# A change to a kernel

A Trainium2 kernel in raw Bass for eight cores. Each change is traced through the code before it is run; then its result is given, and at the end why.

## The inputs

From the reference program:

~~~python
kernel_name = 'mk_sandwich_d1_jaxref_1024_8fa582'
~~~

The reference program's inputs, by name, type and shape, before any split over the cores:

~~~text
L0_attn_x: float32 [8, 4096, 1024]
L0_ffn_slot_init: float32 [64, 1024]
L0_ffn_w1: float32 [2048, 512]
L0_ffn_b1: float32 [512]
L0_ffn_w2: float32 [512, 64]
L0_ffn_b2: float32 [64]
L0_ffn_tau: float32 [1]
L0_ffn_Wih: float32 [3072, 1024]
L0_ffn_Whh: float32 [3072, 1024]
L0_ffn_bih: float32 [3072]
L0_ffn_bhh: float32 [3072]
L0_ffn_wq: float32 [1024, 256]
L0_ffn_bq: float32 [256]
L0_ffn_wk: float32 [1024, 256]
L0_ffn_bk: float32 [256]
L0_ffn_wv: float32 [1024, 1024]
L0_ffn_bv: float32 [1024]
L0_ffn_ln_g: float32 [1024]
L0_ffn_ln_b: float32 [1024]
L0_ffn_wvp: float32 [1024, 1024]
L0_ffn_bvp: float32 [1024]
L0_ffn_wo: float32 [1024, 1024]
L0_ffn_bo: float32 [1024]
~~~

## The kernel

This version passes the check below. Parts that the changes do not touch are left out, as marked.

~~~python
import numpy as np
import ml_dtypes
import concourse.bass as bass
import concourse.mybir as mybir
from concourse.bass_utils import run_bass_kernel_spmd
from contextlib import ExitStack
F32 = mybir.dt.float32
BF16 = mybir.dt.bfloat16
AF = mybir.ActivationFunctionType
OP = mybir.AluOpType
AX = mybir.AxisListType.X
P = 128
NT = 32
NP = NT // 2
D = 1024
H = 512
NS = 64
DQ = 256
# ... lines 19 to 29 stand in the diff
        self.count = 0
        self.ops = []
        self.reached = {}
    def _need(self, need):
        out = []
        for tok in need:
            if tok is None:
                continue
            sem, val = tok
            if self.reached.get(id(sem), 0) < val:
                self.reached[id(sem)] = val
                out.append(tok)
        return out
    def put(self, fn, *need):
        w = self._need(need)
        self.count += 1
        self.ops.append((w, fn, self.sem, 1))
        return (self.sem, self.count)
    def quiet(self, fn, *need):
        self.ops.append((self._need(need), fn, None, 0))
    def dma(self, sem, fn, *need):
        self.ops.append((self._need(need), fn, sem, 16))
        return (sem, 16)
    def wait(self, *need):
        self.ops.append((self._need(need), None, None, 0))
    def play(self, eng):
        for waits, fn, sem, inc in self.ops:
            for s, v in waits:
                eng.wait_ge(s, v)
            if fn is None:
                continue
            ins = fn(eng)
            if sem is not None:
                ins.then_inc(sem, inc)
def _build():
    nc = bass.Bass("TRN2", target_bir_lowering=False)
    def din(name, shp, dt=F32):
        return nc.dram_tensor(name, shp, dt, kind="ExternalInput").ap()
    x_d = din("x", [NT * P, D])
    out_d = nc.dram_tensor("out", [NT * P, D], F32, kind="ExternalOutput").ap()
# ... lines 70 to 76 stand in the diff
    spk_d = din("slotP", [P, H])
    whh_d = din("whh", [3, P, 8 * D])
    wmid_d = din("wmid", [NCHUNK, P, D])
    bih_d = din("bih", [3 * D])
    bhh_d = din("bhh", [3 * D])
    bqk_d = din("bqk", [P, 4])
    bv_d = din("bv", [D])
    lng_d = din("ln_g", [D])
# ... lines 85 to 90 stand in the diff
    x_r = x_d.rearrange("(j p) c -> p j c", p=P)
    out_r = out_d.rearrange("(j p) c -> p j c", p=P)
    def row(ap, n, parts):
        return ap.rearrange("(o j) -> o j", o=1).broadcast_to((parts, n))
    es = ExitStack()
    with es:
        sbt = lambda name, shp, dt=F32: es.enter_context(nc.sbuf_tensor(name, shp, dt))
        nsem = [0]
        def sem(name):
            nsem[0] += 1
            return es.enter_context(nc.semaphore(f"{name}_{nsem[0]}"))
        PE, DV, AC, PO = (Lane(sem(n)) for n in ("pe", "dv", "ac", "po"))
        SP = Lane(None)
        sb_x = sbt("sb_x", [P, NT * D])
        cmat = sbt("cmat", [P, 4 * P], BF16)
        c_e2 = sbt("ce2", [P, NT])
        c_ps = sbt("cps", [P, P])
        alpha = sbt("alpha", [P, NT * NS], BF16)
        gh = sbt("gh", [P, 3 * H])
        sT = sbt("sT", [P, 8 * NS], BF16)
        w2 = sbt("w2_s", [P, 4 * NS], BF16)
        b2b = sbt("b2b", [P, NS])
        mv = sbt("mv", [P, NT * 2])
        nm = sbt("nm", [P, NT])
        r1 = sbt("r1", [P, NT])
        sq = sbt("sqs", [P, NT])
# ... lines 117 to 132 stand in the diff
        R0 = es.enter_context(nc.psum_tensor("R0", [P, D], F32))
        R1 = es.enter_context(nc.psum_tensor("R1", [P, D], F32))
        R2 = es.enter_context(nc.psum_tensor("R2", [P, D], F32))
        R3 = es.enter_context(nc.psum_tensor("R3", [P, D], F32))
        RR = [R0, R1, R2, R3]
        SI = R2[:, 0:H]
        XB = R2[:, H:D].bitcast(BF16)
        BA = R3[:, 0:H]
        BB = R3[:, H:D]
# ... lines 142 to 160 stand in the diff
            return x1b[:, (j % NX1) * D:(j % NX1 + 1) * D]
        def x3s(j):
            return x3b[:, (j % NX3) * D:(j % NX3 + 1) * D]
        xTv = xT[:].rearrange("p (c t k) -> p c t k", t=2, k=P)
        kc = SP.dma(sem("c"), lambda s: s.dma_start(out=cmat[:], in_=cmat_d))
        xin = {}
        def load_x(a, n, *need):
            k = SP.dma(sem("x"), lambda s: s.dma_start(
                out=sb_x[:, a * D:(a + n) * D].rearrange("p (j c) -> p j c", c=D),
                in_=x_r[:, a:a + n, :]), *need)
# ... lines 171 to 240 stand in the diff
            if j >= 2:
                for h in range(2):
                    PE.quiet(lambda e, h=h: e.matmul(R[:, h * H:(h + 1) * H], upr, x1s(j - 2)[:, h * H:(h + 1) * H],
                                                     start=False, stop=False, skip_group_check=True),
                             kx1[j - 2], kx2[j - 2], kq[j - 2])
            if j >= 1:
                for h in range(2):
                    PE.quiet(lambda e, h=h: e.matmul(R[:, h * H:(h + 1) * H], one, x1s(j - 1)[:, h * H:(h + 1) * H],
                                                     start=(j == 1), stop=False, skip_group_check=True),
                             kx1[j - 1], kc)
            PE.quiet(lambda e: e.matmul(R[:, 0:H], tri, x1s(j)[:, 0:H], start=(j == 0), stop=True,
                                        skip_group_check=True), kx1[j], kc)
            kC[j] = PE.put(lambda e: e.matmul(R[:, H:D], tri, x1s(j)[:, H:D], start=(j == 0), stop=True,
                                              skip_group_check=True))
        def sq_c(j):
            kq[j] = AC.put(lambda a: a.activation(junk[:], RR[j % 2][:], AF.Square, scale=1.0 / 32.0,
                                                  accum_out=sq[:, j:j + 1]), kC[j], tt.get("junk"))
            tt["junk"] = kq[j]
        def scale2(j):
            t = PO.put(lambda g: g.tensor_tensor(s2[:, j:j + 1], sq[:, j:j + 1], c_e2[:, j:j + 1], op=OP.add),
                       kq[j], ke2)
            ks2[j] = PO.put(lambda g: g.tensor_tensor(s2[:, j:j + 1], s2[:, j:j + 1], half[:, 0:1], op=OP.pow), t)
        def make_x2(j):
            kx2[j] = DV.put(lambda v: v.scalar_tensor_tensor(xs(j), RR[j % 2][:], s2[:, j:j + 1], xs(j),
                                                             op0=OP.mult, op1=OP.add), ks2[j], kx1[j])
        def sq_x(j):
            kv[j] = AC.put(lambda a: a.activation(junk[:], xs(j), AF.Square, bias=nm[:, j:j + 1],
                                                  accum_out=vr[:, j:j + 1]), kx2[j], tt.get("junk"))
            tt["junk"] = kv[j]
        def make_x3(j):
            t = PO.put(lambda g: g.tensor_scalar(r3[:, j:j + 1], vr[:, j:j + 1], 1.0 / D, EPS,
                                                 op0=OP.mult, op1=OP.add), kv[j])
            t = PO.put(lambda g: g.tensor_tensor(r3[:, j:j + 1], r3[:, j:j + 1], half[:, 0:1], op=OP.pow), t)
            kx3[j] = PO.put(lambda g: g.tensor_scalar(x3s(j), xs(j), nm[:, j:j + 1], r3[:, j:j + 1],
                                                      op0=OP.add, op1=OP.mult),
                            t, kx2[j], ksi.get(j - NX3), kT.get(j - NX3))
        def trans(j):
            for dc in range(8):
                fn = lambda e, dc=dc: e.transpose(XB[:, dc * P:(dc + 1) * P],
                                                  x3s(j)[:, dc * P:(dc + 1) * P], eye)
                if dc < 7:
                    PE.quiet(fn, kx3[j], kxT.get(j - 1))
                else:
                    kT[j] = PE.put(fn)
# ... lines 285 to 308 stand in the diff
                    fn = lambda e, t2=t2, jc=jc: e.matmul(
                        BA[:, t2 * NS:(t2 + 1) * NS], htb[:, jc * 2 * P + t2 * P:jc * 2 * P + (t2 + 1) * P],
                        w2[:, jc * NS:(jc + 1) * NS], start=(t2 == 0 and jc == 0), stop=(jc == 3),
                        skip_group_check=True)
# ... lines 313 to 352 stand in the diff
                                               alpha[:, j * NS:(j + 1) * NS], start=(j == 0 and dc == 0),
                                               stop=(j == NT - 1), skip_group_check=True)
                if dc < 7:
                    PE.quiet(fn, kal[j], kx3[j])
                else:
                    ksi[j] = PE.put(fn)
        kgh = {}
        def gate_h(g, bank, *need):
            for dc in range(8):
# ... lines 362 to 368 stand in the diff
                    else:
                        PE.quiet(fn, kwh[g], kst, *need)
# ... lines 371 to 474 stand in the diff
        bvpt = sbm("bvpt", [P, H])
        gt = sbm("gt", [P, H])
        bt = sbm("bt", [P, H])
        bot = sbm("bot", [P, D])
        aT = sbm("aT", [P, NP * P], BF16)
        siT = sbm("siT", [P, H], BF16)
        snb = sbm("snb", [P, H], BF16)
        snT = sbm("snT", [P, 8 * NS], BF16)
# ... lines 483 to 489 stand in the diff
        bqk = sbm("bqk_s", [P, 4])
        ebd = sbm("ebd", [P, P], BF16)
        ebT = sbm("ebT", [P, P], BF16)
# ... lines 493 to 521 stand in the diff
                s = src[h * H:(h + 1) * H] if n == H else src
                ks.append(SP.dma(sem(name), lambda e, h=h, s=s: e.dma_start(
                    out=dst[h * NS:(h + 1) * NS, :], in_=row(s, n, NS)), *after_ab))
            return ks
        kspk = SP.dma(sem("spk"), lambda e: e.dma_start(out=spk[:], in_=spk_d), *after_ab)
        kbin = bias2("bin", bihn, bih_d[2 * D:3 * D])
        kbv = bias2("bv", bvt, bv_d)
        kbqk = SP.dma(sem("bqk"), lambda e: e.dma_start(out=bqk[:], in_=bqk_d), *after_ab)
        DN = R1[:, 0:NS]
        for j in range(NT):
            fn = lambda e, j=j: e.matmul(DN, one, alpha[:, j * NS:(j + 1) * NS], start=(j == 0), stop=(j == NT - 1))
            if j < NT - 1:
                PE.quiet(fn, kal[j], kx2[NT - 1])
            else:
                kdn = PE.put(fn, kal[j])
        t = DV.put(lambda v: v.tensor_scalar(dnr[:], DN, 1e-8, None, op0=OP.add), kdn, *after_ab)
        t = DV.put(lambda v: v.reciprocal(dnr[:], dnr[:]), t)
        ksiT = DV.put(lambda v: v.tensor_tensor(
            siT[:].rearrange("p (c s) -> p c s", s=NS), SI.rearrange("p (c s) -> p c s", s=NS),
# ... lines 541 to 554 stand in the diff
                    fn = lambda e, dc=dc, h=h: e.matmul(
                        bank[h * NS:(h + 1) * NS, :], lhs[:, dc * NS:(dc + 1) * NS],
                        wch(c0 + dc)[:, h * H:(h + 1) * H], start=(dc == 0), stop=(dc == 7),
                        skip_group_check=True)
# ... lines 559 to 565 stand in the diff
        feed(8)
        pr = gh[:, 0:H]
        pz = gh[:, H:D]
        hn = gh[:, D:D + H]
        t = DV.put(lambda v: v.tensor_tensor(pr, G_R, pr, op=OP.add), kr, kgh[0])
# ... lines 571 to 577 stand in the diff
        kaT = {}
        def alpha_t(q):
            PT = R0[:, H:D].bitcast(BF16)
            for k in range(4):
                fn = lambda e, k=k: e.transpose(PT[:, k * P:(k + 1) * P],
                                                alpha[:, (4 * q + k) * P:(4 * q + k + 1) * P], eye)
                if k < 3:
                    PE.quiet(fn, kal[8 * q + 7], kx2[NT - 2], kaT.get(q - 1))
                else:
                    t = PE.put(fn)
            kaT[q] = AC.put(lambda a: a.activation(aT[:, 4 * q * P:4 * (q + 1) * P], PT[:, 0:4 * P], AF.Identity),
# ... lines 589 to 591 left out
        kn = proj(G_N, siT, 16, ksiT, kx2[NT - 2])
# ... lines 593 to 597 left out
        ksn = DV.put(lambda v: v.scalar_tensor_tensor(snb[:], pr, 0.5, hn, op0=OP.mult, op1=OP.add), t, *after_ab)
        t = DV.put(lambda v: v.scalar_tensor_tensor(hn, pr, 0.5, hn, op0=OP.mult, op1=OP.add), ksn)
        kspb = DV.put(lambda v: v.tensor_tensor(pz, hn, bvt[:], op=OP.add), t, *kbv)
        def turn(dst, src, ksrc, dup=1):
# ... lines 602 to 611 left out
            return tt["xb"]
        tt["xb"] = kxT[NT - 1]
        ksnT = turn(snT, snb, ksn)
        QK = R0[:, 0:H]
        for m in range(4):
            for dc in range(8):
                c = 24 + dc // 2
                o = (dc % 2) * H + m * P
                fn = lambda e, m=m, dc=dc, c=c, o=o: e.matmul(
                    QK[:, m * NS:(m + 1) * NS], wch(c)[:, o:o + P], snT[:, dc * NS:(dc + 1) * NS],
                    start=(m == 0 and dc == 0), stop=(dc == 7), skip_group_check=True)
# ... lines 623 to 629 stand in the diff
            tq = DV.put(lambda v, k=kc2: v.tensor_scalar(
                qd[:, k * P:(k + 1) * P].rearrange("p (u s) -> p u s", s=NS),
                QK[:, k * NS:(k + 1) * NS].unsqueeze(1).broadcast_to((P, 2, NS)), bqk[:, k:k + 1], 1.0 / 16.0,
                op0=OP.add, op1=OP.mult), kqk, kbqk)
            tk = DV.put(lambda v, k=kc2: v.tensor_scalar(
                kTs[:, k * NS:(k + 1) * NS], QK[:, (2 + k) * NS:(3 + k) * NS], bqk[:, 2 + k:3 + k], None,
                op0=OP.add), kqk, kbqk)
# ... lines 637 to 646 left out
        for h in range(2):
            te = AC.put(lambda a, h=h: a.activation(
                ebd[h * NS:(h + 1) * NS, h * NS:(h + 1) * NS], SC[h * NS:(h + 1) * NS, :], AF.Exp,
                bias=sm[h * NS:(h + 1) * NS, 1:2], accum_out=sm[h * NS:(h + 1) * NS, 2:3]), t, kebd)
# ... lines 651 to 661 left out
        kbo = bias2("bo", bot, bo_d, D)
# ... lines 663 to 679 left out
        kynT = turn(siT, snb, kyn)
        ksv = proj(BA, siT, 36, kynT, kvb)
        feed(4)
        ksvb = DV.put(lambda v: v.tensor_tensor(vb[:], BA, bvpt[:], op=OP.add), ksv, *kbvp)
        ksvT = turn(svT, vb, ksvb, dup=2)
        S2 = R0
        for dc in range(8):
            for h in range(2):
                fn = lambda e, dc=dc, h=h: e.matmul(
                    S2[:, h * H:(h + 1) * H], svT[:, dc * P:(dc + 1) * P], wch(44 + dc)[:, h * H:(h + 1) * H],
                    start=(dc == 0), stop=(dc == 7))
# ... lines 691 to 701 stand in the diff
            if j < NT:
                R = RR[j % 4]
                r = (j % 2) * NS
                for h in range(2):
                    fn = lambda e, h=h, R=R, r=r, j=j: e.matmul(
                        R[:, h * H:(h + 1) * H], aT[r:r + NS, (j // 2) * P:(j // 2 + 1) * P],
                        svd[r:r + NS, h * H:(h + 1) * H], start=True, stop=True)
                    if h == 0:
                        PE.quiet(fn, ksvd, kaT[j // 8], kf.get(j - 4))
# ... lines 711 to 713 left out
                t = AC.put(lambda a, R=R, j=j: a.activation(junk2[:], R[:], AF.Square, scale=1.0 / 32.0,
                                                            accum_out=sq[:, j:j + 1]),
# ... lines 716 to 723 left out
                sout.append(SP.dma(sem("out"), lambda s, j=j: s.dma_start(out=out_r[:, j, :], in_=xs(j)), kf[j]))
        SP.wait(*sout)
# ... lines 726 to 728 left out
        def _(s):
            SP.play(s)
        @blk.gpsimd
        def _(g):
            PO.play(g)
        @blk.vector
        def _(v):
            DV.play(v)
        @blk.scalar
        def _(a):
            AC.play(a)
        @blk.tensor
        def _(e):
# ... lines 742 to 753 left out
def kernel(**inputs):
# ... lines 755 to 759 left out
    pm = lambda w: np.ascontiguousarray(w.reshape(-1, P, w.shape[1]).transpose(1, 0, 2).reshape(P, -1))
    wihT = f["Wih"].T
    whhT = f["Whh"].T
    wqk = np.concatenate([f["wq"], f["wk"]], axis=1)
    wmid = np.concatenate(
        [_chunks(np.ascontiguousarray(wihT[:, g * D:(g + 1) * D])) for g in range(3)]
        + [wqk.reshape(4, 2, P, H).transpose(0, 2, 1, 3).reshape(4, P, D)]
# ... lines 767 to 773 stand in the diff
        "wmid": np.ascontiguousarray(wmid),
        "bih": f["bih"], "bhh": f["bhh"],
        "bqk": np.ascontiguousarray(np.concatenate([f["bq"].reshape(2, P), f["bk"].reshape(2, P)]).T),
        "bv": f["bv"], "ln_g": f["ln_g"], "ln_b": f["ln_b"], "bvp": f["bvp"], "bo": f["bo"],
        "c_mat": cm, "c_e2": e2, "c_ps": ps,
    }
    in_maps = [dict(shared, x=np.ascontiguousarray(x[c])) for c in range(NCORES)]
    res = run_bass_kernel_spmd(nc, in_maps, core_ids=list(range(NCORES)))
    return np.stack([r["out"] for r in res.results], axis=0)
~~~

## The check

Each version is built for the chip and then run in the instruction-level simulator with its race detector on. The run must end, and the outputs must be finite and agree with the reference within bounds. A version can fail by a data race, a semaphore race, a deadlock, NaN or inf, wrong values, a read of memory that it has not written, or a refusal by the build. The simulator fills memory that was never written with NaN and refuses most reads of bytes that still belong to an earlier tile. The race detector takes semaphore waits and drains, with what follows from them, as order. Queue order serves between TensorE's matmuls and transposes, except in the row-tile case below; on another engine it does not order a compute instruction's write after an earlier compute instruction's read, whatever the distance. It also counts as data races, when nothing orders them, two engines on one PSUM bank and 32-partition quadrant, reads included; two matmuls from different row tiles of one tiling mode into one bank and quadrant; and two Pool instructions in which different Q7 cores both read or both write the same 16 partitions, the cores being counted from each operand's start partition. A wait on an engine's compute instruction covers its earlier compute instructions. Most reads of SBUF or PSUM bytes last written under another tensor's name are refused, padding included.

## Change 1, to the kernel above

~~~diff
--- before.py
+++ after.py
@@ -19,11 +19,21 @@
 EPS = 1e-5
 NCORES = 8
 NX1 = 5
-NX3 = 6
-NW = 12
-NSTG = 3
+NX3 = 10
+NW = 6
+NMID = 9
+NSL = NW + NMID
 NCHUNK = 52
-PRE = NW
+BY_TILE = ("stats", "make_x1", "cumsum", "sq_c", "scale2", "make_x2", "sq_x", "make_x3", "trans",
+           "evac_t", "slot_in")
+ORDER = [
+    ("cumsum", 2), ("make_x1", 3), ("slot_in", -10), ("evac_t", -2), ("trans", -1), ("sq_c", 2),
+    ("make_x2", 1), ("make_x3", 0), ("evac_t", -1), ("sq_x", 1), ("scale2", 2), ("logits", -2),
+    ("stats", 7), ("slot_in", -9), ("top", -2), ("cumsum", 3), ("make_x1", 4), ("sq_c", 3),
+    ("hidden_b", -1), ("shift", -2), ("make_x2", 2), ("exps", -3), ("hidden_a", -1), ("stats", 8),
+    ("gelu_b", -1), ("scale2", 3), ("sq_x", 2), ("make_x3", 1), ("gelu_a", -1), ("trans", 0),
+    ("weigh", -3),
+]
 class Lane:
     def __init__(self, sem):
         self.sem = sem
@@ -70,7 +80,7 @@
     w1a_d = din("w1a", [P, 8 * H])
     w1b_d = din("w1b", [P, 8 * H])
     w2_d = din("w2", [P, 4 * NS])
-    b1_d = din("b1", [P, 4])
+    b1_d = din("b1", [H])
     b2_d = din("b2", [NS])
     tau_d = din("tau", [1])
     st_d = din("slotT", [P, 8 * NS])
@@ -85,6 +95,7 @@
     lnb_d = din("ln_b", [D])
     bvp_d = din("bvp", [D])
     bo_d = din("bo", [D])
+    wbf_d = nc.dram_tensor("wbf", [NCHUNK, P, D], BF16, kind="Internal").ap()
     cmat_d = din("c_mat", [P, 4 * P], BF16)
     ce2_d = din("c_e2", [P, NT])
     cps_d = din("c_ps", [P, P])
@@ -117,16 +128,13 @@
         s2 = sbt("s2", [P, NT])
         vr = sbt("vr", [P, NT])
         r3 = sbt("r3", [P, NT])
-        half = sbt("half", [P, 2])
+        half = sbt("half", [P, 4])
         tmp = sbt("tmp", [P, 8])
-        m1 = sbt("m1", [P, 1])
         smT = sbt("smT", [P, 8], BF16)
         smf = sbt("smf", [P, 8])
-        cT = sbt("cT", [P, 4])
-        b1s = sbt("b1s", [P, 4])
+        crow = sbt("crow", [P, H], BF16)
         tau = sbt("tau_s", [P, 1])
-        it4 = sbt("it4", [P, 1])
-        nit4 = sbt("nit4", [P, 1])
+        itau = sbt("itau", [P, 1])
         bn6 = sbt("bn6", [P, 24])
         wsl = sbt("wsl", [P, NW * D], BF16)
         tri, upr, one, eye = (cmat[:, k * P:(k + 1) * P] for k in range(4))
@@ -142,19 +150,22 @@
         ea = ExitStack()
         sba = lambda name, shp, dt=F32: ea.enter_context(nc.sbuf_tensor(name, shp, dt))
         x1b = sba("x1b", [P, NX1 * D], BF16)
+        w1a = sba("w1a_s", [P, 8 * H], BF16)
         junk = sba("junk", [P, D], BF16)
-        w1a = sba("w1a_s", [P, 8 * H], BF16)
         xT = sba("xT", [P, 8 * 2 * P], BF16)
         htb = sba("htb", [P, 4 * 2 * P], BF16)
         x3b = sba("x3b_s", [P, NX3 * D], BF16)
-        Lb = sba("Lb", [P, 2 * NS])
-        tb = sba("tb", [P, 2 * NS])
-        ab = sba("ab", [P, 2 * NS])
-        m8 = sba("m8", [P, 16])
-        nb = sba("nb", [P, 2])
-        zb = sba("zb", [P, 2])
-        rz = sba("rz", [P, 2])
-        w1b = wsl[:, 8 * D:8 * D + 8 * H]
+        Lb = sba("Lb", [P, 2 * 4 * NS])
+        db = sba("db", [P, 4 * NS])
+        eb = sba("eb", [P, 4 * NS])
+        mk = sba("mk", [P, 4 * NS])
+        m8 = sba("m8", [P, 2 * 32])
+        zb = sba("zb", [P, 4])
+        rz = sba("rz", [P, 4])
+        w1b = x3b[:, 6 * D:6 * D + 8 * H]
+        b1r = Lb[0:NS, 0:H]
+        whhs = sb_x[:, 20 * D:32 * D].bitcast(BF16)
+        bihs = sb_x[:, 16 * D:17 * D]
         def xs(j):
             return sb_x[:, j * D:(j + 1) * D]
         def x1s(j):
@@ -171,70 +182,62 @@
             for j in range(a, a + n):
                 xin[j] = k
         load_x(0, 1)
+        load_x(1, 1)
         ke2 = SP.dma(sem("e2"), lambda s: s.dma_start(out=c_e2[:], in_=ce2_d))
-        load_x(1, 1)
-        kb1 = SP.dma(sem("b1"), lambda s: s.dma_start(out=b1s[:], in_=b1_d))
+        load_x(2, 2)
         ktau = SP.dma(sem("tau"), lambda s: s.dma_start(out=tau[:], in_=row(tau_d, 1, P)))
+        kb1 = SP.dma(sem("b1"), lambda s: s.dma_start(out=b1r, in_=row(b1_d, H, NS)))
         kb2 = SP.dma(sem("b2"), lambda s: s.dma_start(out=b2b[:], in_=row(b2_d, NS, P)))
-        load_x(2, 2)
-        load_x(4, 4)
-        load_x(8, 4)
+        for a in range(4, 16, 4):
+            load_x(a, 4)
         kps = SP.dma(sem("ps"), lambda s: s.dma_start(out=c_ps[:], in_=cps_d))
-        kbh = []
+        kbh, kbi = [], []
         for g in range(3):
             for h in range(2):
-                kbh.append(SP.dma(sem("bh"), lambda s, g=g, h=h: s.dma_start(
+                kbh.append(AC.dma(sem("bh"), lambda a, g=g, h=h: a.dma_start(
                     out=gh[h * NS:(h + 1) * NS, g * H:(g + 1) * H],
                     in_=row(bhh_d[g * D + h * H:g * D + (h + 1) * H], H, NS))))
-        kbi = []
         for g in range(2):
             for h in range(2):
-                kbi.append(SP.dma(sem("bi"), lambda s, g=g, h=h: s.dma_start(
-                    out=sb_x[h * NS:(h + 1) * NS, 31 * D + g * H:31 * D + (g + 1) * H],
+                kbi.append(AC.dma(sem("bi"), lambda a, g=g, h=h: a.dma_start(
+                    out=bihs[h * NS:(h + 1) * NS, g * H:(g + 1) * H],
                     in_=row(bih_d[g * D + h * H:g * D + (h + 1) * H], H, NS))))
-        for a in range(12, 28, 4):
-            load_x(a, 4)
         def gdma(name, out, in_, *need):
             return PO.dma(sem(name), lambda g: g.dma_start(out=out, in_=in_), *need)
+        khalf = PO.put(lambda g: g.memset(half[:], -0.5))
+        kcz = PO.put(lambda g: g.memset(crow[:], 0.0))
         kst = gdma("st", sT[:], st_d)
+        kw1a = gdma("w1a", w1a[:], w1a_d, xin[3])
         kw1b = gdma("w1b", w1b, w1b_d)
-        kw1a = gdma("w1a", w1a[:], w1a_d)
         kw2 = gdma("w2", w2[:], w2_d)
-        wslg = wsl[:, 0:8 * D]
-        kwh = {0: gdma("whh", wslg, whh_d[0])}
-        khalf = PO.put(lambda g: g.memset(half[:], -0.5))
+        kwh = {g: gdma("whh", whhs[:, 8 * g * D:8 * (g + 1) * D], whh_d[g]) for g in range(2)}
         t = DV.put(lambda v: v.tensor_reduce(smf[:], sT[:].rearrange("p (c s) -> p c s", s=NS),
                                              axis=AX, op=OP.add), kst)
         ksm = DV.put(lambda v: v.tensor_scalar(smT[:], smf[:], 1.0 / NS, None, op0=OP.mult), t)
-        t = DV.put(lambda v: v.tensor_reduce(tmp[:, 0:1], tau[:], axis=AX, op=OP.max,
-                                             apply_absolute_value=True), ktau)
-        t = DV.put(lambda v: v.tensor_scalar(tmp[:, 1:2], tmp[:, 0:1], 0.1, None, op0=OP.add), t)
-        t = DV.put(lambda v: v.reciprocal(tmp[:, 2:3], tmp[:, 1:2]), t)
-        kit = DV.put(lambda v: v.tensor_scalar(it4[:], tmp[:, 2:3], 0.25, None, op0=OP.mult), t)
-        knit = DV.put(lambda v: v.tensor_scalar(nit4[:], tmp[:, 2:3], -0.25, None, op0=OP.mult), t)
-        kgb = PO.put(lambda g: g.tensor_tensor(gh[:, 0:D], gh[:, 0:D], xs(31), op=OP.add), *kbh, *kbi)
-        load_x(28, 4, kgb)
         kst1, kr1, kx1, kC, kq, ks2, kx2, kv, kr3, kx3 = ({} for _ in range(10))
-        kT, kxT, khA, khB, kg, kL, kLe, kal, ksi = ({} for _ in range(9))
+        kT, kxT, khA, khB, kgA, kgB, kL, kLe, kmx, kd, ke, kal, ksi, kag = ({} for _ in range(14))
         tt = {}
         def stats(j):
             b = bn6[:, (j % 2) * 12:(j % 2) * 12 + 12]
             DV.put(lambda v: v.bn_stats(b[:, 0:6], sb_x[:, j * D:j * D + H]), xin[j])
             t = DV.put(lambda v: v.bn_stats(b[:, 6:12], sb_x[:, j * D + H:(j + 1) * D]))
-            tt["ag", j] = DV.put(lambda v: v.bn_aggr(mv[:, 2 * j:2 * j + 2], b), t)
-        def stats_pair(j):
-            mvp = mv[:, 2 * j:2 * j + 4].rearrange("p (t k) -> p t k", k=2)
-            t = tt["ag", j + 1]
-            kst1[j // 2] = DV.put(lambda v: v.tensor_scalar(nm[:, j:j + 2], mvp[:, :, 0], -1.0, None,
-                                                            op0=OP.mult), t)
-            t = PO.put(lambda g: g.tensor_scalar(r1[:, j:j + 2], mvp[:, :, 1], EPS, 1.0,
-                                                 op0=OP.add, op1=OP.mult), t)
-            kr1[j // 2] = PO.put(lambda g: g.tensor_tensor(r1[:, j:j + 2], r1[:, j:j + 2], half[:],
-                                                           op=OP.pow), t, khalf)
+            kag[j] = DV.put(lambda v: v.bn_aggr(mv[:, 2 * j:2 * j + 2], b), t)
+            n = 2 if j in (1, 3) else 4 if j > 3 and j % 4 == 3 else 0
+            if not n:
+                return
+            a = j - n + 1
+            mvp = mv[:, 2 * a:2 * j + 2].rearrange("p (t k) -> p t k", k=2)
+            kn = DV.put(lambda v: v.tensor_scalar(nm[:, a:j + 1], mvp[:, :, 0], -1.0, None, op0=OP.mult), kag[j])
+            t = PO.put(lambda g: g.tensor_scalar(r1[:, a:j + 1], mvp[:, :, 1], EPS, 1.0,
+                                                 op0=OP.add, op1=OP.mult), kag[j])
+            kr = PO.put(lambda g: g.tensor_tensor(r1[:, a:j + 1], r1[:, a:j + 1], half[:, 0:n],
+                                                  op=OP.pow), t, khalf)
+            for q in range(a, j + 1):
+                kst1[q], kr1[q] = kn, kr
         def make_x1(j):
             kx1[j] = PO.put(lambda g: g.tensor_scalar(x1s(j), xs(j), nm[:, j:j + 1], r1[:, j:j + 1],
                                                       op0=OP.add, op1=OP.mult),
-                            kr1[j // 2], kst1[j // 2], kC.get(j - NX1 + 2))
+                            kr1[j], kst1[j], kC.get(j - NX1 + 2))
         def cumsum(j):
             R = RR[j % 2]
             first = j < 2
@@ -285,24 +288,26 @@
         def evac_t(j):
             kxT[j] = DV.put(lambda v: v.tensor_copy(xTv[:, :, j % 2, :],
                                                     XB.rearrange("p (c k) -> p c k", k=P)),
-                            kT[j], khB.get(j // 2 - 1))
+                            kT[j], khA.get(j // 2 - 1), khB.get(j // 2 - 1))
         def hidden(i, bank, jcs, out, *need):
-            n = 0
             for q, jc in enumerate(jcs):
+                ob = bank[:, q * 2 * P:(q + 1) * 2 * P]
                 for dc in range(8):
-                    fn = lambda e, q=q, jc=jc, dc=dc: e.matmul(
-                        bank[:, q * 2 * P:(q + 1) * 2 * P], w1a[:, dc * H + jc * P:dc * H + (jc + 1) * P],
-                        xT[:, dc * 2 * P:(dc + 1) * 2 * P], start=(q == 0 and dc == 0), stop=(dc == 7),
-                        skip_group_check=True)
-                    if q == 1 and dc == 7:
-                        out[i] = PE.put(fn)
-                    else:
-                        PE.quiet(fn, kxT[2 * i], kxT[2 * i + 1], kw1a, *need)
-        def gelu(i, bank, jcs, kh):
-            for q, jc in enumerate(jcs):
-                kg[i, jc] = AC.put(lambda a, q=q, jc=jc: a.activation(
-                    htb[:, jc * 2 * P:(jc + 1) * 2 * P], bank[:, q * 2 * P:(q + 1) * 2 * P], AF.Gelu,
-                    bias=cT[:, jc:jc + 1]), kh[i], kL.get(i - 1), tt["cT"])
+                    PE.quiet(lambda e, jc=jc, dc=dc, ob=ob, q=q: e.matmul(
+                        ob, w1a[:, dc * H + jc * P:dc * H + (jc + 1) * P],
+                        xT[:, dc * 2 * P:(dc + 1) * 2 * P], start=(q == 0 and dc == 0), stop=False,
+                        skip_group_check=True), kxT[2 * i], kxT[2 * i + 1], kw1a, *need)
+                out[i] = PE.put(lambda e, jc=jc, ob=ob: e.matmul(
+                    ob, crow[:, jc * P:(jc + 1) * P], one.unsqueeze(1).broadcast_to((P, 2, P)),
+                    start=False, stop=True, skip_group_check=True), *kcr)
+        def hidden_a(i):
+            hidden(i, BA, (0, 1), khA, kLe.get(i - 1))
+        def hidden_b(i):
+            hidden(i, BB, (2, 3), khB, kgB.get(i - 1), tt.get("ghB"))
+        def gelu_a(i):
+            kgA[i] = AC.put(lambda a: a.activation(htb[:, 0:H], BA, AF.Gelu), khA[i], kL.get(i - 1))
+        def gelu_b(i):
+            kgB[i] = AC.put(lambda a: a.activation(htb[:, H:D], BB, AF.Gelu), khB[i], kL.get(i - 1))
         def logits(i):
             for t2 in range(2):
                 for jc in range(4):
@@ -313,40 +318,49 @@
                     if t2 == 1 and jc == 3:
                         kL[i] = PE.put(fn)
                     else:
-                        PE.quiet(fn, kg[i, 0], kg[i, 1], kg[i, 2], kg[i, 3], kw2)
-        def top_a(i):
+                        PE.quiet(fn, kgA[i], kgB[i], kw2)
+        def Lg(k):
+            return Lb[:, (k % 2) * 4 * NS:(k % 2 + 1) * 4 * NS]
+        def m8g(k, r):
+            v = m8[:, (k % 2) * 32:(k % 2 + 1) * 32].rearrange("p (t k) -> p t k", k=8)
+            return v[:, :, r:r + 1].broadcast_to((P, 4, NS))
+        def by4(ap):
+            return ap.rearrange("p (t s) -> p t s", s=NS)
+        def top(i):
+            k, o = i // 2, (i % 2) * 2 * NS
+            lo = Lg(k)[:, o:o + 2 * NS]
             kLe[i] = DV.put(lambda v: v.tensor_tensor(
-                Lb[:].rearrange("p (t s) -> p t s", s=NS), BA[:, 0:2 * NS].rearrange("p (t s) -> p t s", s=NS),
-                b2b[:].unsqueeze(1).broadcast_to((P, 2, NS)), op=OP.add), kL[i], kb2, tt.get("al"))
+                lo.rearrange("p (t s) -> p t s", s=NS), BA[:, 0:2 * NS].rearrange("p (t s) -> p t s", s=NS),
+                b2b[:].unsqueeze(1).broadcast_to((P, 2, NS)), op=OP.add), kL[i], kb2, kal.get(4 * k - 5))
             for t2 in range(2):
-                t = DV.put(lambda v, t2=t2: v.max(out=m8[:, 8 * t2:8 * t2 + 8], in_=Lb[:, t2 * NS:(t2 + 1) * NS]),
-                           kLe[i])
-            t = DV.put(lambda v: v.tensor_scalar(nb[:], m8[:].rearrange("p (t k) -> p t k", k=8)[:, :, 0],
-                                                 nit4[:], None, op0=OP.mult), t, knit)
-            tt["nb"] = t
-            for t2 in range(2):
-                tt["th"] = AC.put(lambda a, t2=t2: a.activation(
-                    tb[:, t2 * NS:(t2 + 1) * NS], Lb[:, t2 * NS:(t2 + 1) * NS], AF.Tanh,
-                    bias=nb[:, t2:t2 + 1], scale=it4[:]), t, kit, tt.get("al"))
-        def top_b(i):
-            t = DV.put(lambda v: v.tensor_scalar(ab[:], tb[:], -1.0, 1.0, op0=OP.mult, op1=OP.add),
-                       tt["th"], tt.get("sqe"))
-            t = DV.put(lambda v: v.reciprocal(ab[:], ab[:]), t)
-            tt["sqe"] = AC.put(lambda a: a.activation(tb[:], ab[:], AF.Square, bias=tt["m1"], scale=2.0), t,
-                               tt["km1"])
-        def top_c(i):
-            for t2 in range(2):
-                t = DV.put(lambda v, t2=t2: v.scalar_tensor_tensor(
-                    ab[:, t2 * NS:(t2 + 1) * NS], Lb[:, t2 * NS:(t2 + 1) * NS], m8[:, 8 * t2 + 7:8 * t2 + 8],
-                    tb[:, t2 * NS:(t2 + 1) * NS], op0=OP.is_ge, op1=OP.mult, accum_out=zb[:, t2:t2 + 1]),
-                    tt["sqe"])
-            t = DV.put(lambda v: v.reciprocal(rz[:], zb[:]), t)
-            for t2 in range(2):
-                j = 2 * i + t2
-                kal[j] = DV.put(lambda v, t2=t2, j=j: v.tensor_scalar(
-                    alpha[:, j * NS:(j + 1) * NS], ab[:, t2 * NS:(t2 + 1) * NS], rz[:, t2:t2 + 1], None,
-                    op0=OP.mult), t)
-            tt["al"] = kal[2 * i + 1]
+                q = (k % 2) * 32 + (i % 2) * 16 + 8 * t2
+                kmx[i] = DV.put(lambda v, t2=t2, q=q: v.max(out=m8[:, q:q + 8], in_=lo[:, t2 * NS:(t2 + 1) * NS]),
+                                kLe[i])
+        def shift(i):
+            if i % 2:
+                k = i // 2
+                kd[k] = DV.put(lambda v: v.tensor_tensor(by4(db[:]), by4(Lg(k)), m8g(k, 0), op=OP.subtract),
+                               kmx[i], ke.get(k - 1))
+        def exps(i):
+            if i % 2:
+                k = i // 2
+                AC.quiet(lambda a: a.preload_act_table(AF.Exp))
+                ke[k] = AC.put(lambda a: a.activation(eb[:], db[:], AF.Exp, scale=itau[:]), kd[k], kit,
+                               kal.get(4 * k - 1))
+                if k < NT // 4 - 1:
+                    AC.quiet(lambda a: a.preload_act_table(AF.Gelu))
+        def weigh(i):
+            if i % 2:
+                k = i // 2
+                DV.put(lambda v: v.tensor_tensor(by4(mk[:]), by4(Lg(k)), m8g(k, 7), op=OP.is_ge), kmx[i])
+                t = DV.put(lambda v: v.tensor_tensor(eb[:], eb[:], mk[:], op=OP.mult), ke[k], (DV.sem, DV.count))
+                t = DV.put(lambda v: v.tensor_reduce(zb[:], by4(eb[:]), axis=AX, op=OP.add), t)
+                t = DV.put(lambda v: v.reciprocal(rz[:], zb[:]), t)
+                t = DV.put(lambda v: v.tensor_tensor(
+                    by4(alpha[:, 4 * k * NS:4 * (k + 1) * NS]), by4(eb[:]),
+                    rz[:].unsqueeze(2).broadcast_to((P, 4, NS)), op=OP.mult), t)
+                for q in range(4 * k, 4 * k + 4):
+                    kal[q] = t
         def slot_in(j):
             for dc in range(8):
                 fn = lambda e, dc=dc: e.matmul(SI[:, dc * NS:(dc + 1) * NS], x3s(j)[:, dc * P:(dc + 1) * P],
@@ -362,7 +376,7 @@
                 for h in range(2):
                     fn = lambda e, dc=dc, h=h: e.matmul(
                         bank[h * NS:(h + 1) * NS, :], sT[:, dc * NS:(dc + 1) * NS],
-                        wsl[:, dc * D + h * H:dc * D + (h + 1) * H], start=(dc == 0), stop=(dc == 7),
+                        whhs[:, (8 * g + dc) * D + h * H:(8 * g + dc) * D + (h + 1) * H], start=(dc == 0), stop=(dc == 7),
                         skip_group_check=True)
                     if dc == 7 and h == 1:
                         t = PE.put(fn)
@@ -371,104 +385,61 @@
             kgh[g] = DV.put(lambda v: v.tensor_tensor(gh[:, g * H:(g + 1) * H], bank, gh[:, g * H:(g + 1) * H],
                                                       op=OP.add), t, kgb, *kbh)
             return t
-        for qc in range(4):
-            for dc in range(8):
-                fn = lambda e, qc=qc, dc=dc: e.matmul(
-                    BB[:, qc:qc + 1], w1b[:, dc * H + qc * P:dc * H + (qc + 1) * P], smT[:, dc:dc + 1],
-                    start=(qc == 0 and dc == 0), stop=(dc == 7), skip_group_check=True)
-                if qc == 3 and dc == 7:
-                    kcT0 = PE.put(fn)
-                else:
-                    PE.quiet(fn, kw1b, ksm)
-        tt["m1"] = m1[:]
-        tt["km1"] = PO.put(lambda g: g.memset(m1[:], -1.0))
+        for dc in range(8):
+            fn = lambda e, dc=dc: e.matmul(
+                BB[0:NS, :], smT[:, dc:dc + 1].broadcast_to((P, NS)), w1b[:, dc * H:(dc + 1) * H],
+                start=(dc == 0), stop=(dc == 7))
+            if dc == 7:
+                kc0 = PE.put(fn)
+            else:
+                PE.quiet(fn, kw1b, ksm)
+        def const_row():
+            t = DV.put(lambda v: v.tensor_tensor(b1r, BB[0:NS, :], b1r, op=OP.add), kc0, kb1)
+            a = DV.put(lambda v: v.tensor_copy(crow[0:1, :], b1r[0:1, :]), t, kcz)
+            h = DV.put(lambda v: v.tensor_copy(htb[32:33, 0:H], b1r[32:33, :]), t)
+            b = DV.put(lambda v: v.tensor_tensor(crow[32:33, :], b1r[32:33, :], htb[32:33, 0:H], op=OP.subtract),
+                       h, kcz)
+            return a, b
+        def tau_row():
+            t = DV.put(lambda v: v.tensor_reduce(tmp[:, 0:1], tau[:], axis=AX, op=OP.max,
+                                                 apply_absolute_value=True), ktau)
+            t = DV.put(lambda v: v.tensor_scalar(tmp[:, 1:2], tmp[:, 0:1], 0.1, None, op0=OP.add), t)
+            return DV.put(lambda v: v.reciprocal(itau[:], tmp[:, 1:2]), t)
         AC.quiet(lambda a: a.preload_act_table(AF.Gelu))
-        LA = 4
-        for j in range(LA):
-            if j < 2:
-                stats(j)
-            if j == 1:
-                stats_pair(0)
-        make_x1(0)
-        make_x1(1)
-        stats(2)
-        stats(3)
-        stats_pair(2)
-        tt["cT"] = DV.put(lambda v: v.tensor_tensor(cT[:], BB[:, 0:4], b1s[:], op=OP.add), kcT0, kb1)
-        GH_AT = {8: 0, 11: 1, 13: 2}
-        kfree = {}
-        for i in range(NP + 3):
-            p = 2 * i
-            cur = i < NP
-            if cur and p + LA < NT:
-                stats(p + LA)
-            if cur:
-                cumsum(p)
-                sq_c(p)
-                scale2(p)
-            if 1 <= i <= NP:
-                trans(p - 2)
-                evac_t(p - 2)
-            if cur:
-                if p + 2 < NT:
-                    make_x1(p + 2)
-                cumsum(p + 1)
-                sq_c(p + 1)
-            if 1 <= i <= NP:
-                trans(p - 1)
-                evac_t(p - 1)
-            if cur:
-                make_x2(p)
-                scale2(p + 1)
-                if p + 3 < NT:
-                    make_x1(p + 3)
-                sq_x(p)
-            if i >= 3:
-                slot_in(p - 6)
-                slot_in(p - 5)
-            if i in GH_AT:
-                g = GH_AT[i]
-                t = gate_h(g, BB, kg[i - 2, 3])
+        STAGE = dict(stats=stats, make_x1=make_x1, cumsum=cumsum, sq_c=sq_c, scale2=scale2, make_x2=make_x2,
+                     sq_x=sq_x, make_x3=make_x3, trans=trans, evac_t=evac_t, slot_in=slot_in, hidden_a=hidden_a,
+                     hidden_b=hidden_b, gelu_a=gelu_a, gelu_b=gelu_b, logits=logits, top=top, shift=shift,
+                     exps=exps, weigh=weigh)
+        GATE_AT = {4: 0, 6: 1, 8: 2}
+        tw = {}
+        kcast = {}
+        for i in range(-4, NP + 6):
+            if i in GATE_AT:
+                g = GATE_AT[i]
+                t = gate_h(g, BB, kgB[i - 2])
                 tt["ghB"] = kgh[g]
-                if g < 2:
-                    kwh[g + 1] = gdma("whh", wslg, whh_d[g + 1], t)
-                else:
-                    kfree["wsl"] = t
-            if 2 <= i <= NP + 1:
-                logits(i - 2)
-                top_a(i - 2)
-            if 1 <= i <= NP:
-                q = i - 1
-                hidden(q, BA, (0, 1), khA, kLe.get(q - 1), tt["cT"])
-                gelu(q, BA, (0, 1), khA)
-            if cur:
-                make_x2(p + 1)
-                make_x3(p)
-            if 2 <= i <= NP + 1:
-                top_b(i - 2)
-            if 1 <= i <= NP:
-                hidden(q, BB, (2, 3), khB, tt.get("ghB"), kg.get((q - 1, 3)), tt["cT"])
-            if cur:
-                sq_x(p + 1)
-            if 1 <= i <= NP:
-                gelu(q, BB, (2, 3), khB)
-            if cur and p + LA + 1 < NT:
-                stats(p + LA + 1)
-                stats_pair(p + LA)
-            if cur:
-                make_x3(p + 1)
-            if 2 <= i <= NP + 1:
-                top_c(i - 2)
-            if i == 14:
-                for a, b in ((0, 4), (4, 8), (8, NW)):
-                    k = gdma("wm", wsl[:, a * D:b * D].rearrange("p (k c) -> p k c", c=D),
-                             wmid_d[a:b].rearrange("k p c -> p k c"), kfree["wsl"])
-                    for c in range(a, b):
-                        tt["w", c] = k
+                load_x(20 + 4 * g, 4, t)
+            if i == 0:
+                kcr = const_row()
+                kit = tau_row()
+            if i == 1:
+                kgb = PO.put(lambda g: g.tensor_tensor(gh[:, 0:D], gh[:, 0:D], bihs, op=OP.add), *kbh, *kbi)
+                load_x(16, 4, kgb)
+                kwh[2] = gdma("whh", whhs[:, 16 * D:24 * D], whh_d[2])
+            if i == 3:
+                k = gdma("wm", wsl[:].rearrange("p (k c) -> p k c", c=D), wmid_d[0:NW].rearrange("k p c -> p k c"))
+                tw.update((c, k) for c in range(NW))
+            if i in range(4, 10):
+                for c in range(NW + 8 * (i - 4), min(NW + 8 * (i - 3), NCHUNK), 2):
+                    kcast[c] = gdma("cast", wbf_d[c], wmid_d[c])
+            for name, off in ORDER:
+                n = 2 * i + off if name in BY_TILE else i + off
+                if 0 <= n < (NT if name in BY_TILE else NP):
+                    STAGE[name](n)
         ea.close()
         em = ExitStack()
         sbm = lambda name, shp, dt=F32: em.enter_context(nc.sbuf_tensor(name, shp, dt))
-        stg = sbm("stg", [P, NSTG * D])
+        msl = sbm("msl", [P, NMID * D], BF16)
         spk = sbm("spk", [P, H])
         bihn = sbm("bihn", [P, H])
         bvt = sbm("bvt", [P, H])
@@ -483,7 +454,7 @@
         vb = siT
         svT = sbm("svT", [P, 8 * 2 * NS], BF16)
         svd = sbm("svd", [P, D], BF16)
-        svf = stg[:, 0:D]
+        svf = sbm("svf", [P, D])
         dnr = sbm("dnr", [P, NS])
         qd = sbm("qd", [P, 2 * P], BF16)
         kTs = sbm("kTs", [P, 2 * NS], BF16)
@@ -493,29 +464,30 @@
         sm = sbm("smx", [P, 16])
         st3 = sbm("st3", [P, 4])
         last_c = kC[NT - 1]
-        last_h = khB[NP - 1]
+        last_h = khA[NP - 1]
         last_l = kL[NP - 1]
         last_si = ksi[NT - 1]
         last_al = kal[NT - 1]
         last_sqx = kv[NT - 1]
         after_ab = (last_h, last_l, last_si, last_al, last_c, last_sqx)
-        kcast, kdma, kuse = {}, {}, {}
-        def stage(c):
-            s = c % NSTG
-            kdma[c] = SP.dma(sem("stg"), lambda e: e.dma_start(out=stg[:, s * D:(s + 1) * D], in_=wmid_d[c]),
-                             *((last_c, last_sqx) if c - PRE < NSTG else (kcast[c - NSTG],)))
-        def cast(c):
-            s = c % NSTG
-            w = c % NW
-            kcast[c] = PO.put(lambda g: g.tensor_scalar(wsl[:, w * D:(w + 1) * D], stg[:, s * D:(s + 1) * D],
-                                                        1.0, 0.0, op0=OP.mult, op1=OP.add), kdma[c], kuse[c - NW])
-            tt["w", c] = kcast[c]
+        kuse = {}
         def wch(c):
-            w = c % NW
-            return wsl[:, w * D:(w + 1) * D]
-        stream = iter(range(PRE, NCHUNK))
-        for c in range(PRE, PRE + NSTG):
-            stage(c)
+            w = c % NSL
+            return wsl[:, w * D:(w + 1) * D] if w < NW else msl[:, (w - NW) * D:(w - NW + 1) * D]
+        def chunk(c):
+            free = (kuse[c - NSL],) if c >= NSL else (last_c,) if (c % NSL) - NW < NX1 else (last_h,)
+            if c in kcast:
+                tw[c] = SP.dma(sem("w"), lambda e: e.dma_start(out=wch(c), in_=wbf_d[c]), kcast[c], *free)
+            else:
+                tw[c] = gdma("w", wch(c), wmid_d[c], *free)
+        for c in range(NW, NSL):
+            chunk(c)
+        stream = iter(range(NSL, NCHUNK))
+        def feed(n):
+            for _ in range(n):
+                c = next(stream, None)
+                if c is not None:
+                    chunk(c)
         def bias2(name, dst, src, n=H):
             ks = []
             for h in range(2):
@@ -541,14 +513,6 @@
             dnr[:].unsqueeze(1).broadcast_to((P, 8, NS)), op=OP.mult), t, last_si)
         AC.quiet(lambda a: a.preload_act_table(AF.Exp), last_al)
         kebd = DV.put(lambda v: v.memset(ebd[:], 0.0))
-        def feed(n):
-            for _ in range(n):
-                c = next(stream, None)
-                if c is None:
-                    return
-                if c not in kdma:
-                    stage(c)
-                cast(c)
         def proj(bank, lhs, c0, klhs, *need):
             for dc in range(8):
                 for h in range(2):
@@ -559,7 +523,7 @@
                     if h == 1:
                         kuse[c0 + dc] = PE.put(fn)
                     else:
-                        PE.quiet(fn, tt["w", c0 + dc], klhs, *need)
+                        PE.quiet(fn, tw[c0 + dc], klhs, *need)
             return kuse[c0 + 7]
         G_R, G_Z, G_N = BA, BB, R0[:, 0:H]
         kr = proj(G_R, siT, 0, ksiT, kLe[NP - 1])
@@ -571,7 +535,7 @@
         t = AC.put(lambda a: a.activation(pr, pr, AF.Tanh, scale=0.5), t)
         t = DV.put(lambda v: v.scalar_tensor_tensor(hn, pr, 1.0, hn, op0=OP.add, op1=OP.mult), t, kgh[2])
         ku = DV.put(lambda v: v.scalar_tensor_tensor(hn, hn, 0.5, bihn[:], op0=OP.mult, op1=OP.add), t, *kbin)
-        kz = proj(G_Z, siT, 8, ksiT, kg[NP - 1, 3])
+        kz = proj(G_Z, siT, 8, ksiT, kgB[NP - 1])
         feed(8)
         t = DV.put(lambda v: v.tensor_tensor(pz, G_Z, pz, op=OP.add), kz, kgh[1])
         kzt = AC.put(lambda a: a.activation(pz, pz, AF.Tanh, scale=0.5), t)
@@ -623,7 +587,7 @@
                 if m == 3 and dc % 2 == 1:
                     kuse[c] = PE.put(fn)
                 else:
-                    PE.quiet(fn, tt["w", c], ksnT, t)
+                    PE.quiet(fn, tw[c], ksnT, t)
         kqk = kuse[27]
         feed(4)
         for kc2 in range(2):
@@ -691,11 +655,11 @@
                 if dc == 7 and h == 1:
                     ks2v = PE.put(fn)
                 else:
-                    PE.quiet(fn, tt["w", 44 + dc], ksvT, tk, kaT[3])
-        t = DV.put(lambda v: v.scalar_tensor_tensor(svf, S2[:], 1.0, bot[:], op0=OP.mult, op1=OP.add,
-                                                    accum_out=sm[:, 11:12]), ks2v, kcast[NCHUNK - 1], *kbo, *after_ab)
+                    PE.quiet(fn, tw[44 + dc], ksvT, tk, kaT[3])
+        t = DV.put(lambda v: v.scalar_tensor_tensor(svf[:], S2[:], 1.0, bot[:], op0=OP.mult, op1=OP.add,
+                                                    accum_out=sm[:, 11:12]), ks2v, *kbo, *after_ab)
         t = DV.put(lambda v: v.tensor_scalar(sm[:, 12:13], sm[:, 11:12], -1.0 / D, None, op0=OP.mult), t)
-        ksvd = DV.put(lambda v: v.tensor_scalar(svd[:], svf, sm[:, 12:13], None, op0=OP.add), t)
+        ksvd = DV.put(lambda v: v.tensor_scalar(svd[:], svf[:], sm[:, 12:13], None, op0=OP.add), t)
         kP, kf = {}, {}
         sout = []
         for j in range(NT + 1):
@@ -767,7 +731,7 @@
         + [_chunks(f[k]) for k in ("wv", "wvp", "wo")], axis=0)
     shared = {
         "w1a": pm(f["w1"][:D]), "w1b": pm(f["w1"][D:]), "w2": pm(f["w2"]),
-        "b1": np.ascontiguousarray(f["b1"].reshape(4, P).T), "b2": f["b2"], "tau": f["tau"],
+        "b1": f["b1"], "b2": f["b2"], "tau": f["tau"],
         "slotT": pm(np.ascontiguousarray(f["slot_init"].T)),
         "slotP": np.concatenate([f["slot_init"][:, :H], f["slot_init"][:, H:]], axis=0),
         "whh": np.stack([pm(np.ascontiguousarray(whhT[:, g * D:(g + 1) * D])) for g in range(3)]),
~~~

### Trace

1. Hunks in order.
   - Constants: NX3 10, NW 6, NMID 9, NSL 15, and the table ORDER.
   - `b1_d` becomes [H], and DRAM tensor `wbf_d` is added.
   - `half` gets 4 columns. `crow` and `itau` are added; `cT`, `b1s`, `m1`, `it4` and `nit4` go.
   - ea pool: `w1a` follows `x1b`, and `Lb`/`db`/`eb`/`mk`/`m8` are sized for four tiles. `w1b` lies in x3b, `b1r` in Lb, and `whhs`/`bihs` in sb_x.
   - Loads: bias rows move to the AC queue, and statistics are grouped by 2 or 4.
   - evac_t, hidden, gelu, logits and top are reworked, and shift/exps/weigh are added.
   - gate_h reads `whhs`. The constant row goes through BB, and the main loop follows ORDER.
   - Phase B: `msl`, `chunk`, own `svf`, `tw`.
   - Host: b1 is passed plain.

2. Can the new order deadlock? Every token is taken from a dict when its op is appended, so each wait names an op appended earlier, and lanes play in append order. No cycle can form. What remains is a missing key, or a `.get` that returns None too early.

3. Statistics. stats(0) runs at i=-4, stats(1) and (2) at -3, (3) and (4) at -2. make_x1(0) at i=-2 has kr1[0] from stats(1). make_x1(4) at i=0 follows stats(7), which closes group 4..7. At i=2, make_x1(8) follows stats(11). For `bn6`, stats(6) rewrites the slot that bn_aggr(4) read. bn_aggr(5) first waits on a DV count above kag[4], so that closes the WAR.

4. Cumsum chain. cumsum(0) is at i=-1 with x1(0) from i=-2; x1(1) comes second in that pass, before cumsum(1). cumsum(2) at i=0 needs kx2[0], made at i=-1. cumsum(2i+3) needs kx2[2i+1], appended earlier in the pass. x1 slot j%5 waits for kC[j-3], the last reader of x1(j-5).

5. x3 ring of 10. make_x3(2i) wants ksi[2i-10], from slot_in earlier in the same pass, and make_x3(2i+1) wants ksi[2i-9], also earlier. Do slots 6..9 destroy `w1b` (x3b 6D..10D)? make_x3(6) waits kx2[6], a DV op after const_row, whose first op waits kc0, the last read of w1b. Covered transitively.

6. trans and evac. evac_t(2i-2), trans(2i-1), evac_t(2i-1), trans(2i) alternate on XB, and each trans waits kxT[j-1]. evac_t for pair i-1 waits khA[i-2] and khB[i-2], both from the pass before.

7. The constant row. BB[0:64] is written with M=64 and read by DV after kc0. b1r is reduced to a bf16 high part in crow[0] and a remainder in crow[32]; operands start at 32 together, and crow was zeroed under kcz. The product with the `one` slice adds both rows to every token. In BA, q=0 starts the bank; q=1 finds cleared bits and overwrites; the crow matmul then adds. Does hidden_b(0) overwrite BB before DV reads it? It waits kxT[1], a DV op after const_row. Does top(0) overwrite b1r? It waits kL[0], behind the PE waits on kcr. gelu over htb row 32 is ordered in the same way. The moving operand [P,2,P] with a repeated dim gives 256 elements, as the output does. The stationary operand repeats one column in the free dimension. The Trainium skill states nothing against it.

8. BA and BB. logits(i) waits kgA and kgB, so gelu_a has read BA. hidden_a(i) waits kLe[i-1], appended earlier in the pass. hidden_b waits kgB[i-1] and `ghB`. Gate 0 at i=4 waits kgB[2], the latest gelu_b.

9. Softmax. top(2k) writes Lb half k%2 after kal[4k-5], the last tile of group k-2, appended at pass 2k while top(2k) is at 2k+2. shift(k) waits ke[k-1] for db. exps waits kal[4k-1] for eb. In weigh, the multiply waits the mask op through `(DV.sem, DV.count)`, evaluated after that put. Reuse of mk, zb and rz is behind DV self-waits in this chain. slot_in(4k) is at pass 2k+5, weigh at 2k+4; tile 31 falls at pass 20, inside the range. Values: the old ((1+t)/(1-t))² with t=tanh(z), z a quarter of the scaled difference, equals exp(4z), which is `AF.Exp` with scale itau. The column order of m8, (i%2)*16+8*t2, matches four groups of 8.

10. sb_x overlays. Gate g fills tiles 20+4g..23+4g, and `load_x(20 + 4 * g, 4, t)` waits the gate's last matmul. Loads at passes 4, 6, 8 precede stats(20), (24), (28) at passes 6, 8, 10. Tile 16 reloads after kgb at i=1; stats(16) is at i=4.

11. Activation tables. Exp is preloaded before exps and Gelu after, except for k=7 at pass 18. The last gelu is at pass 16, after the Gelu reload of k=6. The Squares in between sit in every set as filler.

12. Space, in bytes per partition.
    - Base: 131072+1024+128+512+4096+6144+1024+512+256+256+768 = 145792.
    - Small tensors, crow and bn6 add 1224; wsl 12288. Sum 159304.
    - ea: 10240+8192+2048+4096+2048+20480+2048+3072+256+32 = 52512. Total 211816.
    - The limit is about 208 KiB, so about 1,000 bytes remain; rounding tiny tensors to 32 costs about a hundred.
    - The old total was about 211136. em grows by 10240 while the base falls by about 11300, so em fits where it did.

13. Phase B overlays. msl is 18432 bytes, exactly x1b plus w1a. Slots 0..4 wait last_c and 5..8 wait last_h. hidden_b precedes hidden_a in ORDER, so khA[15] is the last w1a reader. Other em writes printed wait after_ab, which covers junk, xT, htb, x3b and Lb.

14. Weight ring. After kr, feed(8) takes 15..22 with kuse[0..7]. After kz, 23..30 take kuse[8..15]. The n-th fed chunk needs kuse[n-1], as with the old ring of 12, so the keys exist. Even chunks from 6 to 50 are cast on GpSimd into wbf_d, and the SP load waits kcast[c]. A casting DMA from GpSimd is legal by the DMA page of the Trainium skill. Semaphores come to about 155, against the 256 on the core, of which some are reserved.

15. svf has its own buffer now, so dropping the stage wait leaves nothing exposed. Lines that define `junk2` and guard the aT write are left out.

16. Nothing found fails. The riskiest new access is w1b inside x3b, closed by make_x3's wait on `kx2[j]` behind const_row. The remaining doubts are the narrow space margin and builder acceptance of the broadcast matmul operands. The forecast is a pass.

Verdict before the run: it passes the check (chance of passing: 82 in 100).

### Result

The version passed the check. It also gave the right result on a Trainium2 chip.

## Why change 1 passed

A near version failed with a data race:

~~~text
RaceCondition: Single-core race (core 0)
WRITE(xT) without proper synchronization with prior op READ(xT) which is PE instruction #90, but this WRITE is only synchronized with PE instructions through #80.
Prior Instruction I-2082 :  PE Matmult out=[dt.float32@R3_set+256:[[1024, 128], [1, 256]]] in=[dt.bfloat16@xT_set:[[2048, 128], [1, 256]], dt.bfloat16@w1a_s_set+128:[[4096, 128], [1, 128]]] start_tensor_calc=False stop_tensor_calc=False tile_size=(128, 128) tile_position=(0, 0) 
Current Instruction I-999 : DVE TensorCopy out=[dt.bfloat16@xT_set:[[2048, 128], [256, 8], [1, 128]]] in=[dt.bfloat16@R2_set+1024:[[2048, 128], [1, 1024]]]  update:S[dv_2]++1
~~~

From that version to this one:

~~~diff
--- before.py
+++ after.py
@@ -28,9 +28,9 @@
            "evac_t", "slot_in")
 ORDER = [
-    ("sq_c", 1), ("scale2", 1), ("gelu_b", -2), ("make_x1", 2), ("evac_t", -2), ("hidden_a", -2),
-    ("trans", -1), ("sq_x", 0), ("gelu_a", -2), ("slot_in", -10), ("make_x2", 1), ("evac_t", -1),
-    ("sq_x", 1), ("make_x1", 3), ("make_x3", 0), ("cumsum", 2), ("slot_in", -9), ("logits", -2),
-    ("cumsum", 3), ("hidden_b", -1), ("sq_c", 2), ("stats", 6), ("top", -2), ("scale2", 2),
-    ("exps", -3), ("make_x3", 1), ("shift", -2), ("stats", 7), ("trans", 0), ("make_x2", 2),
+    ("cumsum", 2), ("make_x1", 3), ("slot_in", -10), ("evac_t", -2), ("trans", -1), ("sq_c", 2),
+    ("make_x2", 1), ("make_x3", 0), ("evac_t", -1), ("sq_x", 1), ("scale2", 2), ("logits", -2),
+    ("stats", 7), ("slot_in", -9), ("top", -2), ("cumsum", 3), ("make_x1", 4), ("sq_c", 3),
+    ("hidden_b", -1), ("shift", -2), ("make_x2", 2), ("exps", -3), ("hidden_a", -1), ("stats", 8),
+    ("gelu_b", -1), ("scale2", 3), ("sq_x", 2), ("make_x3", 1), ("gelu_a", -1), ("trans", 0),
     ("weigh", -3),
 ]
@@ -289,5 +289,5 @@
             kxT[j] = DV.put(lambda v: v.tensor_copy(xTv[:, :, j % 2, :],
                                                     XB.rearrange("p (c k) -> p c k", k=P)),
-                            kT[j], khB.get(j // 2 - 1))
+                            kT[j], khA.get(j // 2 - 1), khB.get(j // 2 - 1))
         def hidden(i, bank, jcs, out, *need):
             for q, jc in enumerate(jcs):
@@ -417,5 +417,5 @@
             if i in GATE_AT:
                 g = GATE_AT[i]
-                t = gate_h(g, BB, kgB[i - 3])
+                t = gate_h(g, BB, kgB[i - 2])
                 tt["ghB"] = kgh[g]
                 load_x(20 + 4 * g, 4, t)
@@ -465,5 +465,5 @@
         st3 = sbm("st3", [P, 4])
         last_c = kC[NT - 1]
-        last_h = khB[NP - 1]
+        last_h = khA[NP - 1]
         last_l = kL[NP - 1]
         last_si = ksi[NT - 1]
~~~

The place easiest to break is the single xT buffer: `evac_t(j)` refills half `j % 2`, which both hidden stages of the previous pair still read. Here pass i appends `("hidden_b", -1)` and `("hidden_a", -1)` before `("trans", 0)`, and `evac_t` of that tile comes one pass later. Its wait on `kT[j]` therefore already covers both readers; `khA.get(j // 2 - 1)` states the same order and is redundant in this ORDER.

The near version had `("evac_t", -2), ("hidden_a", -2)` and waited only on `kT[j], khB.get(j // 2 - 1)`. In pass 2, `evac_t(2)` was appended ahead of `hidden_a(0)`. The PE count fits: 8 constant matmuls, 6 and 12 for cumsums 0 to 3, 8 for `trans(0)`, 8 for `trans(1)`, 12 for cumsums 4 and 5, 18 for `hidden_b(0)`, 8 for `trans(2)`, giving 80. Nine matmuls of `hidden_a(0)` follow, and #90 is its jc=1, dc=0 read, matching `w1a_s_set+128` and `R3_set+256`. The refill could also come before that read. Adding the khA wait alone to the old order would have fetched None for the even tiles, such as `evac_t(2)`; `evac_t` of an odd tile is appended after `hidden_a` there.

The deciding rule is the stated check: a write needs a wait that covers earlier reads on another engine, and a wait on an engine's compute instruction covers that engine's earlier compute instructions.

The trace in hindsight. The forecast was right. Step 6 decided it: both hidden stages of the previous pair are appended in the pass before the refill, so their tokens exist. It did not note that `kT[j]` alone already covers them. No step fails in its conclusion, but step 13 is loose: not every printed em write lists after_ab. The `kebd` memset, for one, lists no wait and is safe because the DV lane waited for after_ab at `dnr`. Step 11's claim that Square is filler in every set is a guess; the Trainium skill's activation page names relu, copy, identity and abs. Steps 14 and 15 lean partly on left-out lines. The pass settles the doubts about the margin of about 1,000 bytes and the broadcast matmul operands, and the chip result was right too.

To carry over. When a software-pipelined order table is reshuffled around a single-copy buffer, find the last reader of the old contents for each refill, and check that the token the refill waits on covers it: for compute instructions on one lane, that the reader is the token's instruction or is appended before it. A `.get` on a token not yet appended silently gives no wait.
